# A change to a kernel

A Trainium2 kernel in raw Bass for eight cores. Each change is traced through the code before it is run; then its result is given, and at the end why.

## The inputs

From the reference program:

~~~python
kernel_name = 'mk_adj_resnorm_d1_adj_r2_9a4e15'
_drawn_inputs = setup_inputs
def setup_inputs(seed: int=0):
    np.random.seed(seed)
    _w = jnp.asarray
    def _rec_inputs():
        import jax
        import jax.numpy as jnp
        _gk = jax.random.key(seed)
        x = 7.22e-05 + 1 * jax.random.normal(jax.random.fold_in(_gk, 1), (128, 128, 512), jnp.float32)
        _a = jax.random.bernoulli(jax.random.fold_in(_gk, 2), 0.03125, (128, 128, 128))
        _a = jnp.logical_or(_a, jnp.eye(128, dtype=bool))
        adj = _a.astype(jnp.int32)
        return (x, adj)
    x, adj = _rec_inputs()
    def _L0_gnn_setup():
        import jax, jax.numpy as jnp
        import numpy as np
        import math
        D_MODEL = 512
        N_HEADS = 16
        D_HEAD = D_MODEL // N_HEADS
        B, S = (4, 1024)
        key = jax.random.key(seed)
        ks = jax.random.split(key, 10)
        x = jax.random.normal(ks[0], (B, S, D_MODEL), dtype=jnp.float32)
        mask = jax.random.randint(ks[1], (B, S, S), 0, 2, dtype=jnp.int32)
        eye = jnp.eye(S, dtype=jnp.int32)[None]
        mask = jnp.maximum(mask, eye)
        std = 1.0 / math.sqrt(D_MODEL)
        Wq = jax.random.normal(ks[2], (D_MODEL, D_MODEL), dtype=jnp.float32) * std
        Wk = jax.random.normal(ks[3], (D_MODEL, D_MODEL), dtype=jnp.float32) * std
        Wv = jax.random.normal(ks[4], (D_MODEL, D_MODEL), dtype=jnp.float32) * std
        Wo = jax.random.normal(ks[5], (D_MODEL, D_MODEL), dtype=jnp.float32) * std
        bq = jnp.zeros((D_MODEL,), dtype=jnp.float32)
        bk = jnp.zeros((D_MODEL,), dtype=jnp.float32)
        bv = jnp.zeros((D_MODEL,), dtype=jnp.float32)
        bo = jnp.zeros((D_MODEL,), dtype=jnp.float32)
        return {'x': x, 'mask': mask, 'Wq': Wq, 'bq': bq, 'Wk': Wk, 'bk': bk, 'Wv': Wv, 'bv': bv, 'Wo': Wo, 'bo': bo}
    _L0_gnn_all = _L0_gnn_setup()
    _L0_gnn_in = {k: v for k, v in _L0_gnn_all.items() if k in ('Wq', 'bq', 'Wk', 'bk', 'Wv', 'bv', 'Wo', 'bo')}
    del _L0_gnn_all
    return {'x': x, 'adj': adj, 'L0_gnn_Wq': _L0_gnn_in['Wq'], 'L0_gnn_bq': _L0_gnn_in['bq'], 'L0_gnn_Wk': _L0_gnn_in['Wk'], 'L0_gnn_bk': _L0_gnn_in['bk'], 'L0_gnn_Wv': _L0_gnn_in['Wv'], 'L0_gnn_bv': _L0_gnn_in['bv'], 'L0_gnn_Wo': _L0_gnn_in['Wo'], 'L0_gnn_bo': _L0_gnn_in['bo']}
def setup_inputs(seed=0):
    import zlib
    import numpy as np
    out = dict(_drawn_inputs(seed))
    spreads = {'L0_gnn_bq': (0.0, 0.1),
     'L0_gnn_bk': (0.0, 0.1),
     'L0_gnn_bv': (0.0, 0.1),
     'L0_gnn_bo': (0.0, 0.1)}
    factors = {}
    for name, (base, spread) in spreads.items():
        noise = np.random.default_rng([zlib.crc32(name.encode()), seed]).standard_normal(out[name].shape)
        drawn = base * np.exp(spread * noise) if base else spread * noise
        out[name] = jnp.asarray(drawn.astype(out[name].dtype))
    for name, factor in factors.items():
        out[name] = (out[name] * factor).astype(out[name].dtype)
    return out
~~~

## The kernel

This version passes the check below. Parts that the changes do not touch are left out, as marked.

~~~python
from contextlib import ExitStack
import concourse.bass as bass
import numpy as np
from concourse import mybir
ALU = mybir.AluOpType
ACT = mybir.ActivationFunctionType
F32 = mybir.dt.float32
F32R = mybir.dt.float32r
I32 = mybir.dt.int32
AX_X = mybir.AxisListType.X
NCORES = 8
P = 128
GB = 4
DH = 32
MASKED = -3.0e38
EPS = 1e-5
def gnn_attention(nc, xT, x, adj, Wk, Wq, Wv, Wo, bkqv, bo, out):
    NB, S, D = x.shape
    KC = D // P
    H = D // DH
    HC = H // KC
    TOK = GB * S
    NG = NB // GB
    SCALE = float(DH) ** -0.5
    assert S == P and KC == GB == HC == 4 and NB % GB == 0 and NG >= 2 and NG % 2 == 0
    NU = NG * KC
    K, Q, V, O = range(4)
    A, B = range(2)
    FIRST = ((K, 0), (Q, 0))
    ROW_SLOTS = 8
    V_SLOTS = 7
    OT_SLOTS = 6
    LAST = NU - 1
    BLK = 32
    FINAL = NB - GB
    ADDED = FINAL + 2
    SHIFTED = FINAL - 3
    WARM_UP = 9
    with ExitStack() as ctx:
        def sb(name, shape, dt=F32):
            return ctx.enter_context(nc.sbuf_tensor(name, shape, dt))
        def bank(name, shape):
            return ctx.enter_context(nc.psum_tensor(name, shape, F32))
        def sem(name):
            return ctx.enter_context(nc.semaphore(name))
        w_hi = [sb(f"w{w}_hi", [P, KC, D], F32R) for w in "kqvo"]
        w_lo = [sb(f"w{w}_lo", [P, KC, D], F32R) for w in "kqvo"]
        x_raw = sb("x_raw", [P, 2, TOK])
        w_raw = sb("w_raw", [P, D])
        xT_hi = [sb(f"xT_hi{i}", [P, KC, TOK], F32R) for i in range(2)]
        xT_lo = [sb(f"xT_lo{i}", [P, KC, TOK], F32R) for i in range(2)]
        k_all = sb("k_all", [P, 2, TOK])
        q_all = sb("q_all", [P, 2, TOK])
        v = sb("v", [P, V_SLOTS, D])
        probs = [sb(f"probs{i}", [P, H, S]) for i in range(2)]
        turned_probs = sb("turned_probs", [P, 2, P // BLK, GB // 2, HC, BLK])
        probsT = sb("probsT", [P, H, S])
        oT_hi = sb("oT_hi", [P, OT_SLOTS, TOK], F32R)
        oT_lo = sb("oT_lo", [P, OT_SLOTS, TOK], F32R)
        rows = sb("rows", [P, ROW_SLOTS, D])
        adj_in = sb("adj_in", [P, GB, S], I32)
        mask_add = sb("mask_add", [P, 2, GB, S])
        ident = sb("ident", [P, P])
        ident_r = sb("ident_r", [P, P], F32R)
        bias_cols = sb("bias_cols", [P, 3 * KC])
        scaled_bias = sb("scaled_bias", [P, KC])
        bo_all = sb("bo_all", [P, D])
        neg_max = sb("neg_max", [P, 2, H])
        exp_sum = sb("exp_sum", [P, 2, H])
        inv_sum = sb("inv_sum", [P, 2, H])
        moments = sb("moments", [P, GB, 6])
        mean_var = sb("mean_var", [P, GB, 2])
        var_eps = sb("var_eps", [P, GB])
        rstd = sb("rstd", [P, GB])
        shift = sb("shift", [P, GB])
        minus_half = sb("minus_half", [P, 2])
        eps = sb("eps", [P, 2])
        scores = bank("scores", [P, HC, GB * S])
        pT_bank = [bank(f"pT_bank{i}", [P, HC * S]) for i in range(2)]
        kq_bank = bank("kq_bank", [P, TOK])
        oy_bank = bank("oy_bank", [P, TOK])
        x_loaded = [[sem(f"x{i}_loaded{c}") for c in range(KC)] for i in range(2)]
        half_loaded = [[sem(f"first{n}_half_loaded{i}") for i in range(2)] for n in range(len(FIRST))]
        half_hi = [sem(f"first{n}_half_hi") for n in range(len(FIRST))]
        half_lo = [sem(f"first{n}_half_lo") for n in range(len(FIRST))]
        w_loaded = [[sem(f"w{w}_loaded{i}") for i in range(KC)] for w in "kqvo"]
        biases_loaded, bo_loaded = sem("biases_loaded"), sem("bo_loaded")
        adj_loaded = [sem(f"adj_loaded{i}") for i in range(GB)]
        rows_loaded = [sem(f"rows_loaded{i}") for i in range(ROW_SLOTS)]
        rows_stored = [sem(f"rows_stored{i}") for i in range(ROW_SLOTS)]
        cleared, ident_ready = sem("cleared"), sem("ident_ready")
        w_hi_ready = [sem(f"w{w}_hi_ready") for w in "kqvo"]
        w_lo_ready = [sem(f"w{w}_lo_ready") for w in "kqvo"]
        xT_hi_ready = sem("xT_hi_ready")
        xT_lo_first, xT_lo_ready = sem("xT_lo_first"), sem("xT_lo_ready")
        k_done, k_ready = sem("k_done"), sem("k_ready")
        q_done, q_ready = sem("q_done"), sem("q_ready")
        scores_done, masked, max_ready = sem("scores_done"), sem("masked"), sem("max_ready")
        exp_ready, inv_ready, probs_ready = sem("exp_ready"), sem("inv_ready"), sem("probs_ready")
        late_ready, pT_done, pT_ready = sem("late_ready"), sem("pT_done"), sem("pT_ready")
        turned, moved = sem("turned"), [sem(f"moved{i}") for i in range(2)]
        bias_ready = sem("bias_ready")
        mask_ready, v_done, v_ready = sem("mask_ready"), sem("v_done"), sem("v_ready")
        o_done, o_hi_ready, o_lo_ready = sem("o_done"), sem("o_hi_ready"), sem("o_lo_ready")
        y_done, bo_added, y_added = sem("y_done"), sem("bo_added"), sem("y_added")
        moments_ready, mean_ready = sem("moments_ready"), sem("mean_ready")
        var_ready, rstd_ready, normed = sem("var_ready"), sem("rstd_ready"), sem("normed")
        rows_hi_ready, rows_lo_ready = sem("rows_hi_ready"), sem("rows_lo_ready")
        shift_ready, final_normed = sem("shift_ready"), sem("final_normed")
        def w_staged(w, i):
            if w == V:
                return probs[1][:, HC * i:HC * (i + 1), :].rearrange("p h k -> p (h k)")
            if w < V and i < 2:
                return probs[0][:, HC * (2 * i + w):HC * (2 * i + w + 1), :].rearrange("p h k -> p (h k)")
            if w < V:
                return rows[:, GB, :] if (w, i) == (Q, 3) else v[:, GB + 2 * (i - 2) + w, :]
            return (rows[:, GB + 1, :], x_raw[:, 0, :], x_raw[:, 1, :], w_raw[:])[i]
        def half_block(i):
            return slice(i * D // 2, (i + 1) * D // 2)
        def bias(w, c):
            return bias_cols[:, KC * w + c:KC * w + c + 1]
        def x_staged(g, c):
            if g == 0:
                return probsT[:, HC * c:HC * (c + 1), :].rearrange("p h q -> p (h q)")
            return rows[:, c, :] if g == 1 else x_raw[:, c % 2, :]
        def v_batch(u, slot):
            r = u % KC
            if u < 2:
                b = 2 * u + slot
            elif u <= KC + 1:
                b = u + 2 if slot == A else NB
            elif r == 0:
                b = u + 1 + slot
            elif slot == A and r in (1, 3):
                b = u + 1 + (r == 1)
            else:
                return None
            return b if b < NB else None
        def o_batch(u, slot):
            r = u % KC
            if u > KC and ((r == 1 and slot == B) or r == 2 or (r == 3 and slot == B)):
                return u - 5 + (slot == B and r > 1)
            return None
        def filled_before(u, slot):
            for w in range(u - 1, -1, -1):
                if v_batch(w, slot) is not None:
                    return v_ready, v_batch(w, slot) + 1
                if o_batch(w, slot) is not None:
                    return y_added, o_batch(w, slot) + 1
            return None
        def o_batches(u):
            return [o_batch(u, slot) for slot in (A, B) if o_batch(u, slot) is not None]
        def o_bank(b, slot=None):
            if b < FINAL - 1:
                return pT_bank[slot][:]
            return (kq_bank[:], oy_bank[:])[b - FINAL + 1] if b <= FINAL else scores[:, b - FINAL - 1, :]
        def oT_cells(u):
            return oT_hi[:, u % OT_SLOTS, :], oT_lo[:, u % OT_SLOTS, :]
        def on_act(b):
            return b >= SHIFTED and (b < FINAL or b % 2 == 0)
        def final_count(b):
            if on_act(b):
                return final_normed, len([n for n in range(b + 1) if on_act(n)])
            return normed, len([n for n in range(b + 1) if not on_act(n)])
        def shift_count(b):
            return len([n for n in range(b + 1) if on_act(n)])
        def row_parts(b):
            return xT_hi[NG % 2][:, b - FINAL, :], xT_lo[NG % 2][:, b - FINAL, :]
        def ot_bank(u, half=None):
            if u == LAST and half == 0:
                return kq_bank[:]
            return oy_bank[:] if u < LAST - 1 else scores[:, HC - 1, :]
        def ot_cols(half):
            return slice(0, TOK) if half is None else slice(half * TOK // 2, (half + 1) * TOK // 2)
        def qk_bank(u, which):
            if which == Q and u == 0:
                return oy_bank
            if which == K and u == 1:
                return pT_bank[A]
            return pT_bank[B] if which == Q and 2 < u <= KC + 1 else kq_bank
        def row_slot(b):
            return b % ROW_SLOTS
        def row_uses(b):
            return b // ROW_SLOTS + 1
        def row_cells(b):
            return rows[:, row_slot(b), :]
        def heads(i):
            return slice(HC * i, HC * (i + 1))
        def upto(eng, semaphore, count):
            if count > 0:
                eng.wait_ge(semaphore, count)
        def splits_x(u):
            return [(g, c) for g in range(2, NG) for c in range(KC)
                    if u == (KC - 1 + min(c, 2) if g == 2 else KC * (g - 1) - 2 + c)]
        def by_blocks(u, i):
            return u < LAST or i < GB // 2
        def t_count(i):
            return i - GB // 2 + 1
        def probsT_blocks():
            return probsT[:].rearrange("p h q -> p (h q)").rearrange(
                "p (n a i j c) -> p n a i j c", n=2, a=P // BLK, i=GB // 2, j=HC)
        block = ctx.enter_context(nc.Block())
        @block.sync
        def _(sp):
            def load_x(g, c):
                if g == 2 and c < 2:
                    sp.wait_ge(w_lo_ready[O], c + 2)
                elif g >= 2:
                    sp.wait_ge(xT_lo_ready, KC * (g - 2) + c - 1)
                sp.dma_start(x_staged(g, c), xT[g, c]).then_inc(x_loaded[g % 2][c], 16)
            def move_blocks(u, half):
                sp.wait_ge(turned, GB * u + 2 * half + 2)
                if u == 0:
                    sp.wait_ge(xT_lo_first, KC)
                else:
                    sp.wait_ge(o_done, u)
                for a in range(P // BLK):
                    sp.dma_start(probsT_blocks()[:, half, a, :, :, :].rearrange("p i j c -> p (i j c)"),
                                 turned_probs[BLK * a:BLK * (a + 1), half, :, :, :, :].rearrange(
                                     "p b i j c -> p (b i j c)")).then_inc(moved[half], 16)
            def load_half(n, i):
                w, m = FIRST[n]
                sp.dma_start(w_staged(w, m)[:, half_block(i)], (Wk if w == K else Wq)[m, :, half_block(i)]
                             ).then_inc(half_loaded[n][i], 16)
            def load_weight(w, dram, i):
                sp.dma_start(w_staged(w, i), dram[i]).then_inc(w_loaded[w][i], 16)
            def load_adj(b):
                upto(sp, mask_ready, b - GB + 1)
                sp.dma_start(adj_in[:, b % GB, :], adj[b]).then_inc(adj_loaded[b % GB], 16)
            def load_rows(b):
                if b < GB:
                    sp.wait_ge(xT_lo_first, KC + b + 1)
                elif b < GB + 2:
                    sp.wait_ge(*((w_lo_ready[Q], KC) if b == GB else (w_lo_ready[O], 1)))
                upto(sp, rows_stored[row_slot(b)], 16 * (row_uses(b) - 1))
                sp.dma_start(row_cells(b), x[b]).then_inc(rows_loaded[row_slot(b)], 16)
            def store(b):
                sp.wait_ge(*final_count(b))
                sp.dma_start(out[b], row_cells(b)).then_inc(rows_stored[row_slot(b)], 16)
            load_half(0, 0)
# ... lines 241 to 287 left out
                    for b in range(FINAL, NB):
                        load_rows(b)
            store(FINAL - GB)
            move_blocks(LAST, 0)
            for b in range(FINAL - GB + 1, FINAL):
                store(b)
            for b in range(FINAL + 1, NB, 2):
                store(b)
            for slot in range(ROW_SLOTS):
                sp.wait_ge(rows_stored[slot], 16 * len(range(slot, NB, ROW_SLOTS)))
        @block.gpsimd
        def _(pool):
            def w_low(w, i):
                pool.wait_ge(w_hi_ready[w], i + 1)
                nc.gpsimd.tensor_tensor(w_lo[w][:, i, :], w_staged(w, i), w_hi[w][:, i, :].bitcast(F32),
                                        ALU.subtract).then_inc(w_lo_ready[w], 1)
            def xT_low(g, c):
                pool.wait_ge(xT_hi_ready, KC * g + c + 1)
                nc.gpsimd.tensor_tensor(xT_lo[g % 2][:, c, :], x_staged(g, c),
                                        xT_hi[g % 2][:, c, :].bitcast(F32),
                                        ALU.subtract).then_inc(xT_lo_ready, 1)
            def mask(b):
                g, i = divmod(b, GB)
                pool.wait_ge(adj_loaded[i], 16 * (g + 1))
                upto(pool, masked, KC * KC * (g - 1))
                nc.gpsimd.tensor_scalar(mask_add[:, g % 2, i, :].rearrange("p (b r) -> p b r", r=BLK),
                                        adj_in[:, i, :].rearrange("p (r b) -> p b r", r=BLK), 0.0, MASKED,
                                        ALU.is_equal, ALU.mult).then_inc(mask_ready, 1)
            def plain_mask(i):
                if i == GB // 2:
                    pool.wait_ge(masked, GB * (NU - KC))
                nc.gpsimd.tensor_scalar(mask_add[:, NG % 2, i, :], adj_in[:, i, :], 0.0, MASKED,
                                        ALU.is_equal, ALU.mult).then_inc(mask_ready, 1)
            def normalise(u, i):
                two = u % 2
                pool.wait_ge(inv_ready, GB * u + i + 1)
                nc.gpsimd.tensor_tensor(probs[two][:, heads(i), :], probs[two][:, heads(i), :],
                                        inv_sum[:, two, heads(i)].unsqueeze(2).broadcast_to([P, HC, S]),
                                        ALU.mult).then_inc(probs_ready, 1)
            def add_bo(b):
                if b == 0:
                    pool.wait_ge(bo_loaded, 16)
                pool.wait_ge(rows_loaded[row_slot(b)], 16 * row_uses(b))
                nc.gpsimd.tensor_tensor(row_cells(b), row_cells(b), bo_all[:],
                                        ALU.add).then_inc(bo_added, 1)
            def inverse_deviation(b):
                cell = slice(b % GB, b % GB + 1)
                pool.wait_ge(mean_ready, b + 1)
                nc.gpsimd.tensor_tensor(var_eps[:, cell], mean_var[:, b % GB, 1:2], eps[:, :1],
                                        ALU.add).then_inc(var_ready, 1)
                pool.wait_ge(var_ready, b + 1)
                nc.gpsimd.tensor_tensor(rstd[:, cell], var_eps[:, cell], minus_half[:, :1],
                                        ALU.pow).then_inc(rstd_ready, 1)
            def mean_shift(b):
                cell = slice(b % GB, b % GB + 1)
                pool.wait_ge(rstd_ready, b + 1)
                nc.gpsimd.tensor_scalar(shift[:, cell], mean_var[:, b % GB, 0:1], rstd[:, cell], -1.0,
                                        ALU.mult, ALU.mult).then_inc(shift_ready, 1)
            def rows_low(b):
                pool.wait_ge(rows_hi_ready, b - ADDED + 1)
                hi, lo = row_parts(b)
                nc.gpsimd.tensor_tensor(lo, row_cells(b), hi.bitcast(F32),
                                        ALU.subtract).then_inc(rows_lo_ready, 1)
            def final_scales(b):
                two = slice(b % GB, b % GB + 2)
                pool.wait_ge(mean_ready, b + 2)
                nc.gpsimd.tensor_tensor(var_eps[:, two], mean_var[:, two, 1], eps[:],
                                        ALU.add).then_inc(var_ready, 2)
                pool.wait_ge(var_ready, b + 2)
                pool.wait_ge(*final_count(FINAL - 3 if b == FINAL else FINAL - 1))
                nc.gpsimd.tensor_tensor(rstd[:, two], var_eps[:, two], minus_half[:],
                                        ALU.pow).then_inc(rstd_ready, 2)
                mean_shift(b)
            nc.gpsimd.memset(ident[:], 0.0).then_inc(cleared, 1)
            pool.wait_ge(cleared, 1)
            nc.gpsimd.affine_select(out=ident[:], in_=ident[:], compare_op=ALU.not_equal, fill=1.0, base=0,
                                    pattern=[[-1, P]], channel_multiplier=1).then_inc(ident_ready, 1)
            pool.wait_ge(ident_ready, 1)
            nc.gpsimd.tensor_copy(ident_r[:], ident[:]).then_inc(ident_ready, 1)
            nc.gpsimd.memset(minus_half[:], -0.5).then_inc(cleared, 1)
            nc.gpsimd.memset(eps[:], EPS).then_inc(cleared, 1)
            for b in range(GB):
                mask(b)
            pool.wait_ge(cleared, 3)
            for i in range(GB):
                normalise(0, i)
            for u in range(1, LAST):
                for g, c in splits_x(u - 1):
                    xT_low(g, c)
                if u == 1:
                    mask(GB)
                if u == 2:
                    w_low(O, 0)
                    w_low(O, 1)
                normalise(u, 0)
                if o_batch(u - 1, B) is not None:
                    inverse_deviation(o_batch(u - 1, B))
                normalise(u, 1)
                if u == 2:
                    w_low(O, 2)
                if o_batch(u, A) is not None:
                    inverse_deviation(o_batch(u, A))
                normalise(u, 2)
                if u == 2:
                    w_low(O, 3)
                normalise(u, 3)
                for b in o_batches(u + 1) if u < LAST - 1 else range(FINAL - 1, FINAL + 2):
                    add_bo(b)
                if u == 2:
                    mask(GB + 1)
                    mask(GB + 2)
                if u == 3:
                    mask(GB + 3)
                if u >= KC and u + 4 < NB:
                    mask(u + 4)
                if u == FINAL:
                    for i in range(GB // 2, GB):
                        plain_mask(i)
            normalise(LAST, 0)
            mean_shift(SHIFTED)
            normalise(LAST, 1)
            add_bo(FINAL + 2)
            add_bo(FINAL + 3)
            rows_low(FINAL + 2)
            rows_low(FINAL + 3)
            inverse_deviation(FINAL - 2)
            mean_shift(FINAL - 2)
            inverse_deviation(FINAL - 1)
            mean_shift(FINAL - 1)
            final_scales(FINAL)
            final_scales(FINAL + 2)
        @block.scalar
        def _(act):
            def w_high(w, i):
                act.wait_ge(w_loaded[w][i], 16)
                nc.scalar.activation(w_hi[w][:, i, :], w_staged(w, i), ACT.Copy).then_inc(w_hi_ready[w], 1)
            def half_high(n, i):
                w, m = FIRST[n]
                act.wait_ge(half_loaded[n][i], 16)
                nc.scalar.activation(w_hi[w][:, m, half_block(i)], w_staged(w, m)[:, half_block(i)],
                                     ACT.Copy).then_inc(w_hi_ready[w] if i else half_hi[n], 1)
            def xT_high(g, c):
                act.wait_ge(x_loaded[g % 2][c], 16 * (g // 2 + 1))
                upto(act, q_done, KC * (g - 1))
                nc.scalar.activation(xT_hi[g % 2][:, c, :], x_staged(g, c), ACT.Copy).then_inc(xT_hi_ready, 1)
            def k_out(u):
                c = u % KC
                act.wait_ge(k_done, u + 1)
                upto(act, scores_done, u - 1)
                cut = TOK if u < LAST else TOK // 2
                last = nc.scalar.activation(
                    k_all[:, u % 2, :cut].rearrange("p (i b r) -> p i b r", b=P // BLK, r=BLK),
                    qk_bank(u, K)[:, :cut].rearrange("p (i r b) -> p i b r", b=P // BLK, r=BLK),
                    ACT.Identity, bias=bias(K, c))
                if cut < TOK:
                    last = nc.scalar.activation(k_all[:, u % 2, cut:], kq_bank[:, cut:],
                                                ACT.Identity, bias=bias(K, c))
                last.then_inc(k_ready, 1)
            def q_out(u):
                c = u % KC
                act.wait_ge(q_done, u + 1)
                upto(act, scores_done, u - 1)
                nc.scalar.activation(q_all[:, u % 2, :], qk_bank(u, Q)[:], ACT.Identity,
                                     bias=scaled_bias[:, c:c + 1], scale=SCALE).then_inc(q_ready, 1)
            def v_out(b, slot):
                act.wait_ge(v_done, b + 1)
                upto(act, o_done, KC * ((b - V_SLOTS) // GB + 1))
                if b in (GB, GB + 2):
                    act.wait_ge(w_lo_ready[K], 3 + (b - GB) // 2)
                if b == GB + 1:
                    act.wait_ge(w_lo_ready[Q], 3)
                nc.scalar.activation(v[:, b % V_SLOTS, :], pT_bank[slot][:], ACT.Copy).then_inc(v_ready, 1)
            def evict_v(u, slot):
                if v_batch(u, slot) is not None:
                    v_out(v_batch(u, slot), slot)
            def exps(u, i):
                two = u % 2
                act.wait_ge(max_ready, GB * u + i + 1)
                for h in range(HC * i, HC * (i + 1)):
                    last = nc.scalar.activation(probs[two][:, h, :], probs[two][:, h, :], ACT.Exp,
                                                bias=neg_max[:, two, h:h + 1],
                                                accum_out=exp_sum[:, two, h:h + 1])
                last.then_inc(exp_ready, 1)
            def probsT_out(u, i):
                act.wait_ge(pT_done, t_count(i))
                act.wait_ge(o_done, u)
                nc.scalar.activation(probsT[:, heads(i), :].rearrange("p h q -> p (h q)"), pT_bank[i % 2][:],
                                     ACT.Copy).then_inc(pT_ready, 1)
            def oT_high(u, half=None):
                cols = ot_cols(half)
                act.wait_ge(o_done, u + 1 + (half or 0))
                upto(act, y_done, GB * ((u - OT_SLOTS) // KC + 1))
                nc.scalar.activation(oT_cells(u)[0][:, cols], ot_bank(u, half)[:, cols], ACT.Identity,
                                     bias=bias(V, u % KC)).then_inc(o_hi_ready, 1)
            def rows_high(b):
                act.wait_ge(bo_added, b + 1)
                act.wait_ge(q_done, FINAL)
                nc.scalar.activation(row_parts(b)[0], row_cells(b), ACT.Copy).then_inc(rows_hi_ready, 1)
            def final_result(b):
                cell = slice(b % GB, b % GB + 1)
                upto(act, rows_lo_ready, b - ADDED + 1)
                act.wait_ge(shift_ready, shift_count(b))
                nc.scalar.activation(row_cells(b), o_bank(b) if b >= ADDED else row_cells(b), ACT.Identity, bias=shift[:, cell],
                                     scale=rstd[:, cell]).then_inc(final_normed, 1)
            half_high(0, 0)
            xT_high(0, 0)
# ... lines 494 to 555 left out
            exps(LAST, 3)
            final_result(SHIFTED)
            rows_high(FINAL + 2)
            rows_high(FINAL + 3)
# ... lines 560 to 565 left out
            for b in range(FINAL, NB, 2):
                final_result(b)
                act.wait_ge(*final_count(b))
                nc.scalar.dma_start(out[b], row_cells(b)).then_inc(rows_stored[row_slot(b)], 16)
        @block.vector
        def _(dve):
            def w_low(w, i):
                dve.wait_ge(w_hi_ready[w], i + 1)
                nc.vector.tensor_tensor(w_lo[w][:, i, :], w_staged(w, i), w_hi[w][:, i, :].bitcast(F32),
                                        ALU.subtract).then_inc(w_lo_ready[w], 1)
            def half_low(n, i):
                w, m = FIRST[n]
                dve.wait_ge(*((w_hi_ready[w], m + 1) if i else (half_hi[n], 1)))
                nc.vector.tensor_tensor(w_lo[w][:, m, half_block(i)], w_staged(w, m)[:, half_block(i)],
                                        w_hi[w][:, m, half_block(i)].bitcast(F32),
                                        ALU.subtract).then_inc(w_lo_ready[w] if i else half_lo[n], 1)
            def xT_low(g, c):
                dve.wait_ge(xT_hi_ready, KC * g + c + 1)
                nc.vector.tensor_tensor(xT_lo[g % 2][:, c, :], x_staged(g, c),
                                        xT_hi[g % 2][:, c, :].bitcast(F32),
                                        ALU.subtract).then_inc(xT_lo_first, 1)
            def masked_scores(u, i):
                g = u // KC + (not by_blocks(u, i))
                if u % KC == 0 or not by_blocks(u, i):
                    dve.wait_ge(mask_ready, GB * (u // KC) + i + 1 + (0 if by_blocks(u, i) else GB // 2))
                dve.wait_ge(scores_done, u + 1)
                if (u, i) == (0, 0):
                    dve.wait_ge(w_lo_ready[K], 2)
                    dve.wait_ge(w_lo_ready[Q], 2)
                if (u, i) == (1, 0):
                    dve.wait_ge(w_lo_ready[V], KC)
                upto(dve, turned, GB * (u - 2) + i + 1)
                nc.vector.tensor_tensor(probs[u % 2][:, heads(i), :],
                                        scores[:, :, i * S:(i + 1) * S],
                                        mask_add[:, g % 2, i, :].unsqueeze(1).broadcast_to([P, HC, S]),
                                        ALU.add).then_inc(masked, 1)
            def maxima(u, i):
                two = u % 2
                dve.wait_ge(masked, GB * u + i + 1)
                nc.vector.tensor_reduce(neg_max[:, two, heads(i)], probs[two][:, heads(i), :], axis=AX_X,
                                        op=ALU.max, negate=True).then_inc(max_ready, 1)
            def masked_maxima(u, i):
                masked_scores(u, i)
                masked_scores(u, i + 1)
                maxima(u, i)
                maxima(u, i + 1)
            def inverse_sums(u, i):
                two = u % 2
                dve.wait_ge(exp_ready, GB * u + i + 1)
                nc.vector.reciprocal(inv_sum[:, two, heads(i)], exp_sum[:, two, heads(i)]).then_inc(inv_ready, 1)
            def turn(u, i):
                half = i // 2
                dve.wait_ge(probs_ready, GB * u + i + 1)
                upto(dve, moved[half], 64 * u)
                nc.vector.transpose(turned_probs[:, half, :, i % 2, :, :].rearrange("p b j c -> p j b c"),
                                    probs[u % 2][:, heads(i), :].rearrange("p j (b c) -> p j b c", c=BLK)
                                    ).then_inc(turned, 1)
            def normalise(u, i):
                two = u % 2
                inverse_sums(u, i)
                dve.wait_ge(inv_ready, GB * u + i + 1)
                nc.vector.tensor_tensor(probs[two][:, heads(i), :], probs[two][:, heads(i), :],
                                        inv_sum[:, two, heads(i)].unsqueeze(2).broadcast_to([P, HC, S]),
                                        ALU.mult).then_inc(late_ready, 1)
            def oT_low(u, half=None):
                cols = ot_cols(half)
                dve.wait_ge(o_hi_ready, u + 1 + (half or 0))
                hi, lo = oT_cells(u)
                nc.vector.scalar_tensor_tensor(lo[:, cols], ot_bank(u, half)[:, cols], bias(V, u % KC),
                                               hi[:, cols].bitcast(F32), ALU.add,
                                               ALU.subtract).then_inc(o_lo_ready, 1)
            def residual(b, slot=None):
                dve.wait_ge(y_done, b + 1)
                dve.wait_ge(bo_added, b + 1)
                nc.vector.tensor_tensor(row_cells(b), o_bank(b, slot), row_cells(b),
                                        ALU.add).then_inc(y_added, 1)
            def moments_of(b):
                if b < ADDED:
                    dve.wait_ge(y_added, b + 1)
                    nc.vector.bn_stats(moments[:, b % GB, :], row_cells(b)).then_inc(moments_ready, 1)
                else:
                    dve.wait_ge(y_done, b + 1)
                    nc.vector.bn_stats(moments[:, b % GB, :], o_bank(b)).then_inc(moments_ready, 1)
            def mean_and_variance(b):
                dve.wait_ge(moments_ready, b + 1)
                if b > FINAL:
                    dve.wait_ge(shift_ready, b - FINAL)
                nc.vector.bn_aggr(mean_var[:, b % GB, :], moments[:, b % GB, :]).then_inc(mean_ready, 1)
            def result(b):
                cell = b % GB
                dve.wait_ge(rstd_ready, b + 1)
                nc.vector.tensor_scalar(row_cells(b), row_cells(b) if b < ADDED else o_bank(b), mean_var[:, cell, 0:1],
                                        rstd[:, cell:cell + 1], ALU.subtract, ALU.mult).then_inc(normed, 1)
            def residual_of(u, slot):
                if o_batch(u, slot) is not None:
                    residual(o_batch(u, slot), slot)
            def statistics_of(u, slot):
                if o_batch(u, slot) is not None:
                    moments_of(o_batch(u, slot))
                    mean_and_variance(o_batch(u, slot))
            def result_of(u, slot):
                if o_batch(u, slot) is not None:
                    result(o_batch(u, slot))
            half_low(0, 0)
            xT_low(0, 0)
            half_low(1, 0)
            xT_low(0, 1)
            half_low(0, 1)
            xT_low(0, 2)
            half_low(1, 1)
            xT_low(0, 3)
            w_low(K, 1)
            w_low(Q, 1)
            dve.wait_ge(biases_loaded, 16)
            nc.vector.tensor_scalar(scaled_bias[:], bias_cols[:, KC:2 * KC], SCALE, None,
                                    ALU.mult).then_inc(bias_ready, 1)
            for i in range(KC):
                w_low(V, i)
            for i in range(GB):
                masked_scores(0, i)
                maxima(0, i)
            w_low(K, 2)
            inverse_sums(0, 0)
            inverse_sums(0, 1)
            w_low(Q, 2)
            masked_scores(1, 0)
            maxima(1, 0)
            turn(0, 0)
            inverse_sums(0, 2)
            w_low(K, 3)
            turn(0, 1)
            inverse_sums(0, 3)
            turn(0, 2)
            masked_scores(1, 1)
            maxima(1, 1)
            turn(0, 3)
            masked_scores(1, 2)
            maxima(1, 2)
            w_low(Q, 3)
            inverse_sums(1, 0)
            masked_scores(1, 3)
            maxima(1, 3)
            xT_low(1, 0)
            xT_low(1, 1)
            inverse_sums(1, 1)
            turn(1, 0)
            xT_low(1, 2)
            inverse_sums(1, 2)
            turn(1, 1)
            xT_low(1, 3)
            inverse_sums(1, 3)
            turn(1, 2)
            for u in range(2, LAST):
                if u > KC + 1:
                    oT_low(u - 2)
                masked_scores(u, 0)
                maxima(u, 0)
                masked_scores(u, 1)
                maxima(u, 1)
                turn(u - 1, 3)
                statistics_of(u - 1, B)
                masked_scores(u, 2)
                maxima(u, 2)
                inverse_sums(u, 0)
                masked_scores(u, 3)
                maxima(u, 3)
                residual_of(u, A)
                statistics_of(u, A)
                if u <= KC + 1:
                    oT_low(u - 2)
                inverse_sums(u, 1)
                turn(u, 0)
                result_of(u - 1, B)
                inverse_sums(u, 2)
                turn(u, 1)
                if u < LAST - 1:
                    residual_of(u, B)
                    inverse_sums(u, 3)
                    result_of(u, A)
                    turn(u, 2)
            inverse_sums(LAST - 1, 3)
            turn(LAST - 1, 2)
            residual_of(LAST - 1, B)
            turn(LAST - 1, 3)
            masked_scores(LAST, 0)
            maxima(LAST, 0)
            masked_scores(LAST, 1)
            oT_low(LAST - 2)
            maxima(LAST, 1)
            inverse_sums(LAST, 0)
            masked_scores(LAST, 2)
            masked_scores(LAST, 3)
            maxima(LAST, 2)
            inverse_sums(LAST, 1)
            maxima(LAST, 3)
            turn(LAST, 0)
            turn(LAST, 1)
            oT_low(LAST - 1)
            normalise(LAST, 2)
            normalise(LAST, 3)
            residual(FINAL - 1)
            statistics_of(LAST - 1, B)
            moments_of(FINAL - 1)
            mean_and_variance(FINAL - 1)
            oT_low(LAST, 0)
            oT_low(LAST, 1)
            for b in range(FINAL, NB):
                if b < ADDED:
                    residual(b)
                moments_of(b)
                mean_and_variance(b)
            result(FINAL + 1)
            result(FINAL + 3)
        @block.tensor
        def _(pe):
            def three_passes(dst, left, right, ready=None, chunks=range(KC)):
                for c in chunks:
                    if ready is not None:
                        ready(c)
                    for a, b in ((0, 0), (0, 1), (1, 0)):
                        last = nc.tensor.matmul(dst, left[a](c), right[b](c), start=(c == 0 and a == b),
                                                stop=(c == KC - 1 and a == 1))
                return last
            def x_ready(g, c):
                if g < 2:
                    pe.wait_ge(xT_lo_first, KC * g + c + 1)
                else:
                    pe.wait_ge(xT_lo_ready, KC * (g - 2) + c + 1)
            def high_product(n, c):
                w, m = FIRST[n]
                pe.wait_ge(*((half_hi[n], 1) if c < KC // 2 else (w_hi_ready[w], m + 1)))
                pe.wait_ge(xT_hi_ready, c + 1)
                nc.tensor.matmul(qk_bank(m, w)[:], w_hi[w][:, m, P * c:P * (c + 1)], xT_hi[0][:, c, :],
                                 start=(c == 0), stop=False)
            def low_products(n, c):
                w, m = FIRST[n]
                pe.wait_ge(*((half_lo[n], 1) if c < KC // 2 else (w_lo_ready[w], m + 1)))
                pe.wait_ge(xT_lo_first, c + 1)
                nc.tensor.matmul(qk_bank(m, w)[:], w_hi[w][:, m, P * c:P * (c + 1)], xT_lo[0][:, c, :],
                                 start=False, stop=False)
                last = nc.tensor.matmul(qk_bank(m, w)[:], w_lo[w][:, m, P * c:P * (c + 1)], xT_hi[0][:, c, :],
                                        start=False, stop=(c == KC - 1))
                if c == KC - 1:
                    last.then_inc((k_done, q_done)[w], 1)
            def project(u, which, done):
                g, m = divmod(u, KC)
                def ready(c):
                    if u < KC:
                        pe.wait_ge(w_lo_ready[which], m + 1)
                    x_ready(g, c)
                three_passes(qk_bank(u, which)[:],
                             [lambda c: w_hi[which][:, m, P * c:P * (c + 1)],
                              lambda c: w_lo[which][:, m, P * c:P * (c + 1)]],
                             [lambda c: xT_hi[g % 2][:, c, :], lambda c: xT_lo[g % 2][:, c, :]],
                             ready if m == 0 or g == 0 else None).then_inc(done, 1)
            def k_of(u):
                if u > 0 and qk_bank(u - 1, Q) is kq_bank:
                    pe.wait_ge(q_ready, u)
                elif u > 0:
                    pe.wait_ge(k_ready, u)
                project(u, K, k_done)
            def q_of(u):
                if qk_bank(u, Q) is kq_bank:
                    pe.wait_ge(k_ready, u + 1 if u > 1 else 1)
                elif u > 0:
                    pe.wait_ge(v_ready, KC)
                    pe.wait_ge(q_ready, u)
                project(u, Q, q_done)
            def v_of(b, slot):
                g, cols = b // GB, slice(b % GB * S, (b % GB + 1) * S)
                def ready(c):
                    if b == 0:
                        pe.wait_ge(w_lo_ready[V], c + 1)
                    x_ready(g, c)
                three_passes(pT_bank[slot][:],
                             [lambda c: xT_hi[g % 2][:, c, cols], lambda c: xT_lo[g % 2][:, c, cols]],
                             [lambda c: w_hi[V][:, c, :], lambda c: w_lo[V][:, c, :]],
                             ready if b % GB == 0 else None).then_inc(v_done, 1)
            def scores_of(u):
                pe.wait_ge(k_ready, u + 1)
                pe.wait_ge(q_ready, u + 1)
                upto(pe, masked, GB * u)
                for i in range(GB):
                    cols = slice(i * S, (i + 1) * S)
                    for j in range(HC):
                        head = slice(DH * j, DH * (j + 1))
                        last = nc.tensor.matmul(scores[:, j, cols], q_all[head, u % 2, cols], k_all[head, u % 2, cols],
                                                start=True, stop=True, tile_position=(DH * j, 0))
                last.then_inc(scores_done, 1)
            def probs_transposed(u, i):
                pe.wait_ge(late_ready, t_count(i))
                pe.wait_ge(*filled_before(LAST, i % 2))
                for j in range(HC):
                    last = nc.tensor.transpose(pT_bank[i % 2][:, j * S:(j + 1) * S],
                                               probs[u % 2][:, HC * i + j, :], ident[:])
                last.then_inc(pT_done, 1)
# ... lines 862 to 886 left out
            def output_projection(b, slot=None, chunks=range(KC)):
                g, cols = b // GB, slice(b % GB * S, (b % GB + 1) * S)
                def ready(c):
                    if b == 0:
                        pe.wait_ge(w_lo_ready[O], c + 1)
                    pe.wait_ge(o_lo_ready, KC * g + c + 1 + (b >= NB - GB // 2 and c == KC - 1))
# ... lines 893 to 899 left out
            def fill(u, slot):
                if filled_before(u, slot) is not None:
                    pe.wait_ge(*filled_before(u, slot))
                if (u, slot) == (0, A):
                    pe.wait_ge(k_ready, 2)
                if (u, slot) == (KC + 1, B):
                    pe.wait_ge(q_ready, KC + 2)
                if v_batch(u, slot) is not None:
                    v_of(v_batch(u, slot), slot)
                if o_batch(u, slot) is not None:
                    output_projection(o_batch(u, slot), slot)
            def keep_clock(count):
                for _ in range(count):
                    nc.tensor.matmul(scores[:, 0, :P], ident[:], ident[:], start=True, stop=True)
            def add_rows(b):
                pe.wait_ge(ident_ready, 2)
                pe.wait_ge(rows_lo_ready, b - ADDED + 1)
                for part in row_parts(b):
                    nc.tensor.matmul(o_bank(b), ident_r[:], part, start=False, stop=False)
# ... lines 919 to 981 left out
def kernel(x, adj, L0_gnn_Wq, L0_gnn_bq, L0_gnn_Wk, L0_gnn_bk, L0_gnn_Wv, L0_gnn_bv, L0_gnn_Wo, L0_gnn_bo):
# ... lines 983 to 985 left out
    NB, S, D = x.shape
    per_core, KC = NB // NCORES, D // P
    def column_blocks(w):
        return np.asarray(w).reshape(KC, P, KC, P).transpose(2, 1, 0, 3).reshape(KC, P, D)
    def row_chunks(w):
        return np.asarray(w).reshape(KC, P, D)
    def columns(b):
        return np.asarray(b).reshape(KC, P).T
# ... lines 994 to 1000 left out
    for core in range(NCORES):
        own = slice(core * per_core, (core + 1) * per_core)
        xT = x[own].reshape(per_core // GB, GB * S, KC, P).transpose(0, 2, 3, 1)
        arrays = {"xT": xT, "x": x[own], "adj": adj[own], **shared}
        maps.append({name: np.ascontiguousarray(a) for name, a in arrays.items()})
    nc = bacc.Bacc("TRN2", target_bir_lowering=False, num_devices=1)
    args = [nc.dram_tensor(name, a.shape, mybir.dt.from_np(a.dtype), kind="ExternalInput").ap()
            for name, a in maps[0].items()]
    args.append(nc.dram_tensor("result", (per_core, S, D), F32, kind="ExternalOutput").ap())
# ... lines 1010 to 1013 left out
~~~

## The check

Each version is built for the chip and then run in the instruction-level simulator with its race detector on. The run must end, and the outputs must be finite and agree with the reference within bounds. A version can fail by a data race, a semaphore race, a deadlock, NaN or inf, wrong values, a read of memory that it has not written, or a refusal by the build. The simulator fills memory that was never written with NaN and refuses most reads of bytes that still belong to an earlier tile.

## Change 1, to the kernel above

~~~diff
--- before.py
+++ after.py
@@ -106,6 +106,7 @@
         moments_ready, mean_ready = sem("moments_ready"), sem("mean_ready")
         var_ready, rstd_ready, normed = sem("var_ready"), sem("rstd_ready"), sem("normed")
         rows_hi_ready, rows_lo_ready = sem("rows_hi_ready"), sem("rows_lo_ready")
+        last_var_ready = sem("last_var_ready")
         shift_ready, final_normed = sem("shift_ready"), sem("final_normed")
         def w_staged(w, i):
             if w == V:
@@ -348,16 +349,12 @@
                 hi, lo = row_parts(b)
                 nc.gpsimd.tensor_tensor(lo, row_cells(b), hi.bitcast(F32),
                                         ALU.subtract).then_inc(rows_lo_ready, 1)
-            def final_scales(b):
+            def last_deviations(b):
                 two = slice(b % GB, b % GB + 2)
-                pool.wait_ge(mean_ready, b + 2)
-                nc.gpsimd.tensor_tensor(var_eps[:, two], mean_var[:, two, 1], eps[:],
-                                        ALU.add).then_inc(var_ready, 2)
-                pool.wait_ge(var_ready, b + 2)
-                pool.wait_ge(*final_count(FINAL - 3 if b == FINAL else FINAL - 1))
+                pool.wait_ge(*final_count(FINAL - 1))
+                pool.wait_ge(last_var_ready, 2)
                 nc.gpsimd.tensor_tensor(rstd[:, two], var_eps[:, two], minus_half[:],
                                         ALU.pow).then_inc(rstd_ready, 2)
-                mean_shift(b)
             nc.gpsimd.memset(ident[:], 0.0).then_inc(cleared, 1)
             pool.wait_ge(cleared, 1)
             nc.gpsimd.affine_select(out=ident[:], in_=ident[:], compare_op=ALU.not_equal, fill=1.0, base=0,
@@ -414,8 +411,11 @@
             mean_shift(FINAL - 2)
             inverse_deviation(FINAL - 1)
             mean_shift(FINAL - 1)
-            final_scales(FINAL)
-            final_scales(FINAL + 2)
+            inverse_deviation(FINAL)
+            mean_shift(FINAL)
+            pool.wait_ge(*final_count(SHIFTED))
+            inverse_deviation(FINAL + 1)
+            last_deviations(FINAL + 2)
         @block.scalar
         def _(act):
             def w_high(w, i):
@@ -651,6 +651,18 @@
                 if b > FINAL:
                     dve.wait_ge(shift_ready, b - FINAL)
                 nc.vector.bn_aggr(mean_var[:, b % GB, :], moments[:, b % GB, :]).then_inc(mean_ready, 1)
+            def last_variances(b):
+                two = slice(b % GB, b % GB + 2)
+                dve.wait_ge(mean_ready, b + 2)
+                dve.wait_ge(rstd_ready, FINAL)
+                nc.vector.tensor_scalar(var_eps[:, two], mean_var[:, two, 1], EPS, None,
+                                        ALU.add).then_inc(last_var_ready, 2)
+            def last_shift(b):
+                cell = slice(b % GB, b % GB + 1)
+                dve.wait_ge(shift_ready, shift_count(FINAL))
+                dve.wait_ge(rstd_ready, b + 2)
+                nc.vector.tensor_scalar(shift[:, cell], mean_var[:, b % GB, 0:1], rstd[:, cell], -1.0,
+                                        ALU.mult, ALU.mult).then_inc(shift_ready, 1)
             def result(b):
                 cell = b % GB
                 dve.wait_ge(rstd_ready, b + 1)
@@ -774,7 +786,9 @@
                     residual(b)
                 moments_of(b)
                 mean_and_variance(b)
+            last_variances(FINAL + 2)
             result(FINAL + 1)
+            last_shift(FINAL + 2)
             result(FINAL + 3)
         @block.tensor
         def _(pe):
~~~

### Trace

1. The diff in order:
 - A semaphore `last_var_ready` is added.
 - On GpSimd, `final_scales` becomes `last_deviations`. It keeps only the pow over two cells of `rstd`, behind `final_normed` and `last_var_ready`. The two-cell add, its `mean_ready` and `var_ready` waits and the trailing `mean_shift` go.
 - The GpSimd tail calls `inverse_deviation(FINAL)`, `mean_shift(FINAL)`, a `final_normed` wait, `inverse_deviation(FINAL + 1)`, `last_deviations(FINAL + 2)`.
 - VectorE gains `last_variances` (writes `var_eps`) and `last_shift` (writes `shift`, increments `shift_ready`).
 - The VectorE tail calls them around `result(FINAL + 1)`.

2. Constants. x has 128 batches over 8 cores, so NB=16, NG=4, NU=16, LAST=15, FINAL=12, ADDED=14, SHIFTED=9. `on_act` holds for 9, 10, 11, 12, 14. Hence `final_count(9)` is final_normed 1, `final_count(11)` is final_normed 3, `shift_count(12)` is 4 and `shift_count(14)` is 5. Cells are b % 4: 12→0, 13→1, 14→2, 15→3.

3. `rstd_ready` totals. Batches 0 to 11 add one each in `inverse_deviation`, giving 12. Then batch 12 gives 13, batch 13 gives 14 and `last_deviations(14)` adds 2, giving 16. Consumers: `mean_shift(12)` waits 13, `result(13)` waits 14, `last_shift(14)` waits 14+2=16, `result(15)` waits 16. Each value is produced by the instruction that fills the cell being read. All increments come from GpSimd compute instructions, so no count can stand in for another.

4. `var_ready` totals. Batch 12 raises it to 13 and batch 13 to 14; the waits are 13 and 14. Nothing waits for 15 or 16 any more, because `last_deviations` waits for `last_var_ready` 2, which one VectorE instruction supplies. The pow therefore reads `var_eps[:, 2:4]` after it has been written.

5. Can GpSimd overwrite `rstd[0]` early in `inverse_deviation(12)`? The old guard, final_normed 1, now comes later. The last user of cell 0 was batch 8. `o_batch(13, B)` is 8, and `result_of(u - 1, B)` runs it on VectorE at u=14. The pow needs `mean_ready` 13, from `mean_and_variance(12)`, which sits behind `result(8)` on the same queue; the PSUM page of the Trainium skill calls VectorE's queue strict FIFO. FIFO alone is an issue statement. Is completion closed as well? `statistics_of(14, A)` and later instructions wait for chained completions, and the vector page says the next operation does not start until the pipe empties unless another start rule applies. `result(8)` is followed by many instructions that wait on other engines. For a concrete chain: after it come `turn(14, 1)`, later `turn(15, 0)`, `oT_low(15, 1)`, and `residual(12)` waiting for PE. The read of `rstd[0]` is finished long before.

6. Cell 1. Its old readers are `mean_shift(9)` on GpSimd and `final_result(9)` on ScalarE. `pool.wait_ge(*final_count(SHIFTED))` is final_normed 1, incremented by `final_result(9)`, which itself waited for `shift_ready` 1 from `mean_shift(9)`. This wait precedes all of `inverse_deviation(13)`. The first removed guard is thus only moved to the cell that needs it.

7. Cells 2 and 3 of `rstd`. Readers are `final_result(10)` and `final_result(11)`, with the matching `mean_shift` calls. `final_count(11)` gives final_normed 3. ScalarE's lines 560 to 565 are left out, but the earlier code waited for the same count before the same write. The printed order places `final_result(SHIFTED)` before them and 12 after them, and the count formula numbers them 1, 2, 3, 4.

8. `var_eps[:, 2:4]` gains a VectorE writer. Old accesses are the add and pow of batches 10 and 11 on GpSimd. `dve.wait_ge(rstd_ready, FINAL)` is 12, reached only when the pow of batch 11 completes; the pow of batch 10 gave 11 and `mean_shift(10)` waited for it. Nothing on GpSimd later writes those cells: batches 12 and 13 use cells 0 and 1. The source `mean_var[:, 2:4, 1]` is ready at `mean_ready` 16, which `dve.wait_ge(mean_ready, 14 + 2)` requires.

9. `shift_ready` now has two incrementing engines. GpSimd provides 9→1, 10→2, 11→3, 12→4. Could VectorE's increment land among them and satisfy ScalarE's wait for 4 falsely? `dve.wait_ge(shift_ready, shift_count(FINAL))` is 4, so all four GpSimd increments precede it. ScalarE's wait for 5 in `final_result(14)` can be met only by `last_shift(14)`. VectorE's own waits for 1, 2, 3 in `mean_and_variance` are earlier on its queue.

10. `shift[:, 2:3]` was last read by `final_result(10)`. `last_shift` waits for `rstd_ready` 16, which follows `last_deviations`, which followed final_normed 3. Its inputs are `mean_var[2]` (completed by the `mean_ready` 16 wait) and `rstd[2]` (the same `rstd_ready` 16).

11. `final_result(12)` can now start earlier, since it no longer needs `mean_ready` 14. It rewrites row 12. Its `shift_ready` 4 depends on `rstd_ready` 13 and `mean_ready` 13; `mean_and_variance(12)` waited for `moments_ready` 13, so bn_stats has read the row, and that waited for `y_added` 13. Only SBUF is touched, so starting beside VectorE's reads of scores creates no bank conflict. `final_result(14)` reads scores bank 1 while `result(15)` reads bank 2; `moments_of(14)` finished before `mean_ready` 16.

12. Circular waits? GpSimd at batch 12 needs only `mean_and_variance(12)`, which has no `shift_ready` wait. VectorE needs shift_ready 1, 2, 3 for 13, 14, 15, all issued before that. `last_variances` needs 12 and comes ahead of `result(13)`. GpSimd's last pow needs it and final_normed 3, neither of which depends on `result(13)` or `last_shift`. ScalarE's final_result(14) waits for `last_shift`, and no VectorE instruction waits on ScalarE after it. The queues drain.

13. Operands and arithmetic. `last_variances` has an fp32 [128, 2] source with step 2, an immediate and None, the form `scaled_bias` uses. `last_shift` has one pointer scalar and one immediate; the skill's vector page allows a [P, 1] operand or a constant. All start at partition 0, so no quadrant hazard arises. Values stay variance+EPS, power -0.5 and -mean·rstd. The semaphore list is near a hundred, below the 256 on the core, of which some are reserved. `minus_half` is two columns, matching the two-cell pow. `normed` still counts 10 for 13 and 11 for 15, as `store` expects.

14. Weighing. No fault was found. The riskiest new access is VectorE's write of `var_eps[:, 2:4]`, closed by `dve.wait_ge(rstd_ready, FINAL)`; next is the shared `shift_ready`, closed by the wait for `shift_count(FINAL)`. The forecast is that this version passes.

Verdict before the run: it passes the check (chance of passing: 92 in 100).

### Result

The version passed the check. It also gave the right result on a Trainium2 chip.

## Why change 1 passed

A near version failed with a semaphore race:

~~~text
SemaphoreRace: DVE (I-2151) increments semaphore 195:var_ready from 14 to 16 and is not ordered after Pool (I-673)'s wait for it >= 13, which can be met by Pool (I-671) (incremented it to 13) and also by this update: on hardware the wait may pass after either.
~~~

From that version to this one:

~~~diff
--- before.py
+++ after.py
@@ -107,4 +107,5 @@
         var_ready, rstd_ready, normed = sem("var_ready"), sem("rstd_ready"), sem("normed")
         rows_hi_ready, rows_lo_ready = sem("rows_hi_ready"), sem("rows_lo_ready")
+        last_var_ready = sem("last_var_ready")
         shift_ready, final_normed = sem("shift_ready"), sem("final_normed")
         def w_staged(w, i):
@@ -352,5 +353,5 @@
                 two = slice(b % GB, b % GB + 2)
                 pool.wait_ge(*final_count(FINAL - 1))
-                pool.wait_ge(var_ready, b + 2)
+                pool.wait_ge(last_var_ready, 2)
                 nc.gpsimd.tensor_tensor(rstd[:, two], var_eps[:, two], minus_half[:],
                                         ALU.pow).then_inc(rstd_ready, 2)
@@ -656,5 +657,5 @@
                 dve.wait_ge(rstd_ready, FINAL)
                 nc.vector.tensor_scalar(var_eps[:, two], mean_var[:, two, 1], EPS, None,
-                                        ALU.add).then_inc(var_ready, 2)
+                                        ALU.add).then_inc(last_var_ready, 2)
             def last_shift(b):
                 cell = slice(b % GB, b % GB + 1)
~~~

Both GpSimd and VectorE now write `var_eps`, so the danger is a count that either engine could supply. `last_variances` waits for `mean_ready` 16 and `rstd_ready` 12. Those order it after the pow of batch 11 and, through `shift_ready` 3, after `mean_shift(11)`. Nothing orders it after GpSimd's `inverse_deviation(12)` and `mean_shift(12)`.

In the near version it ended in `.then_inc(var_ready, 2)`. The message names that update, 14 to 16 in that run, against Pool's wait for 13. It could equally land while the count is 12, give 14, and let the pow of batch 12 start before its own add has finished. The rule, from the message: a wait must not be open to an increment unordered with it and with the intended one.

Here the update goes to `last_var_ready`, which has one increment and one wait, `pool.wait_ge(last_var_ready, 2)`. Only GpSimd increments `var_ready`.

`shift_ready` still has two incrementing engines. `dve.wait_ge(shift_ready, shift_count(FINAL))` is 4, so `last_shift` can add the fifth count only after GpSimd's four. The memory is covered by `dve.wait_ge(rstd_ready, FINAL)` for `var_eps` cells 2 and 3, by final_normed 1 for `rstd` cell 1, and by final_normed 3 for cells 2 and 3.

The trace in hindsight. Steps 4 and 9 decided it: step 4 gives the VectorE write its own semaphore, and step 9 orders the fifth count of `shift_ready` behind the fourth. Step 4 did not name the race that a shared `var_ready` would bring.

Step 5 is false in "`statistics_of(14, A)` and later instructions wait for chained completions", offered as work after `result(8)`. In the trip u=14, `statistics_of(u, A)` stands before `result_of(u - 1, B)`. The later chain that the step names, `turn(14, 1)` to `residual(12)`, does follow it.

Step 7 rested partly on left-out ScalarE lines for batches 10 and 11. The pass settles for the simulator that the order there raised no report, and that `shift_ready` with two ordered incrementing engines is accepted.

To carry over. When part of a two-engine chain moves to the other engine, check for each semaphore it increments that the new increment is ordered after every earlier increment that a pending wait expects or after that wait itself, or that it has a semaphore of its own.
